# A change to a kernel

A Trainium2 kernel in raw Bass. Each change is traced through the code before it is run; then its result is given, and at the end why.

## The inputs

From the reference program:

~~~python
kernel_name = 'mk_gnn_preln_d1_gnn_r32_9c816e'
~~~

The reference program's inputs, by name, type and shape:

~~~text
x: float32 [3125, 128]
src: int32 [103125]
dst: int32 [103125]
edge_attr_16: float32 [103125, 16]
L0_gnn_W1: float32 [5, 256, 256]
L0_gnn_B1: float32 [5, 256]
L0_gnn_BNW: float32 [5, 256]
L0_gnn_BNB: float32 [5, 256]
L0_gnn_W2: float32 [5, 128, 256]
L0_gnn_B2: float32 [5, 128]
L0_gnn_EW: float32 [5, 128, 16]
L0_gnn_EB: float32 [5, 128]
~~~

## The kernel

This version passes the check below. Parts that the changes do not touch are left out, as marked.

~~~python
import concourse.bass as bass
from concourse import mybir
from contextlib import ExitStack
P = 128
N_NODES, D = 3125, 128
N_EDGES, EDGE_F = 103125, 16
HID = 2 * D
LAYERS = 5
EPS = 1e-5
NODE_TILES = -(-N_NODES // P)
LAST_ROWS = N_NODES - (NODE_TILES - 1) * P
REC = 1 + EDGE_F
# ... lines 13 to 15 left out
COLS = 25 * 7 * SC
STRIPS = COLS // SC
GROUPS = COLS // GW
CHUNKS = 7
CW = COLS // CHUNKS
# ... lines 21 to 28 left out
CNT_BANKS = 3
# ... lines 30 to 35 left out
BLOCKS = 1 + -(-(GROUPS - BLOCK0) // GB)
KEYG = BLOCK0 + (BLOCKS - 1) * GB
# ... lines 38 to 40 left out
ROW_TILES = 33
RUN = 11
TILES = ROW_TILES * NODE_TILES
STEPS = -(-(-(-N_EDGES // P)) // RUN)
DW = 40
LEAD = 6
ATTR_PARTS = ((0, 2), (2, 4), (4, 9), (9, 16), (16, 25))
DST_ROWS = (13, 12)
ACT_FIRST, ACT_STEPS, ACT_RUN = 18, 28, 4
ACT_ROWS, MIDDLE, ACT_FAR = 2 * RUN + 1, DW // 2, 200.0
ACT_PARTS = RUN * ACT_STEPS // ACT_RUN
ORDER = -(-N_EDGES // P)
# ... lines 53 to 57 left out
UW = 4 * P
TERMS = 6
SK = TERMS * REC
PIECES = 2
# ... lines 62 to 68 stand in the diff
FIRST_UNITS = 4
ACT_RELUS, DVE_RELUS = 12, 2
LN_SCALE = 1024.0
TOP = 2.0 ** 14
ALU = mybir.AluOpType
ACT = mybir.ActivationFunctionType
F32, BF16, FP16, I32 = mybir.dt.float32, mybir.dt.bfloat16, mybir.dt.float16, mybir.dt.int32
AX = mybir.AxisListType
W1A, W2T, B1, BNW, BNB, B2 = 0, 256, 512, 514, 516, 518
# ... lines 78 to 84 stand in the diff
ds = bass.ds
STAGE, DST_AT, TAB_AT, X_AT, ATTR_AT = 616, 1640, 1706, 1772, 2028
SUMS_AT, SQUARES_AT, SHIFT_AT, NORM_AT = 7, 20, 34, 36
BOUNDS_TILE = 14
KEYS_OUT_AT, KEYS_IN_AT = 3, 6
PICK_AT, OV_KEYS_AT, CHECK_AT = 32, 45, 74
# ... lines 91 to 95 left out
    def __init__(self, engine, sem, base=0):
        self.engine, self.sem, self.base, self.n = engine, sem, base, 0
    def then(self, ins):
        self.n += 1
        ins.then_inc(self.sem, 1)
        self.engine.wait_ge(self.sem, self.base + self.n)
# ... lines 102 to 104 left out
    return 0 if b == 0 else BLOCK0 + (b - 1) * GB
def block_of(u):
    return 0 if u < STRIPS0 else 1 + (u - STRIPS0) // (GB // SG)
def starts_strip(b):
# ... lines 109 to 114 stand in the diff
    return u // PAIR + sum(at <= u for at in OV_AT)
def overflow_batch(c):
    return OV_AT[c] // PAIR + sum(at < OV_AT[c] for at in OV_AT)
def last_counted(n):
# ... lines 119 to 122 left out
def overflow_at(c):
    return OV_AT[c] + sum(at < OV_AT[c] for at in OV_AT)
def window_of(i, q):
    return P * (i // 3) + 43 * (i % 3) + 4 * q - 17
def last_step(c):
    return max(i for i in range(STEPS) if window_of(i, 0) < (c + 1) * CW)
# ... lines 129 to 131 left out
def vector_steps(i):
    return sum(act_index(j) is None for j in range(i))
def step_strip(i):
    return max(i - LEAD, 0)
# ... lines 136 to 142 left out
def gin_program(nc, x, first, dst_lin, pair_lin, order, dst_win, src, dst, attr, consts, wpack, mpack, dst_act, pattern, ones_row, out,
                rest_dram, starts, picks, keys_dram):
    assert COLS % CHUNKS == 0 and CW % SC == 0 and CHUNKS % 2 == 1 and UNITS % 2 == 1
    assert SG * AW <= 512 and PAD_TILES % BATCH == 0 and TILES * P >= N_EDGES and STEPS * RUN <= TILES
    with ExitStack() as whole:
        def sem(name):
            return whole.enter_context(nc.semaphore(name))
        def sb(ctx, name, shape, dt):
            return ctx.enter_context(nc.sbuf_tensor(name, shape, dt))
        banks = [whole.enter_context(nc.psum_tensor(f"bank{i}", [P, 512], F32)) for i in range(8)]
        adj_t = sb(whole, "adj", [P, NODE_TILES * COLS], BF16)
        adj = adj_t[:, :].rearrange("p (k c) -> p k c", k=NODE_TILES)
# ... lines 155 to 159 left out
        cst = sb(whole, "const_rows", [P, C_COLS], F32)
# ... lines 161 to 189 left out
        def edge_weight_pieces(V, steps, mt, bank):
            m_a, m_b = cst[0:SK, M_A:M_A + 1], cst[0:SK, M_B:M_B + 1]
            steps.then(V.tensor_copy(m6[:, :], bank[0:SK, 0:HID]))
            steps.then(V.scalar_tensor_tensor(mt[:, :], m6[:, :], m_a, bank[0:SK, 0:HID], ALU.mult, ALU.add))
            steps.then(V.tensor_copy(m6[:, :], mt[:, :]))
            steps.then(V.scalar_tensor_tensor(mt[:, :], m6[:, :], m_b, mt[:, :], ALU.mult, ALU.add))
# ... lines 196 to 198 left out
        def bound_parts(V, steps, uw, ab, ub):
# ... lines 200 to 202 left out
            steps.then(V.scalar_tensor_tensor(ub, ab[:, 0:2], float(N_NODES) ** 0.5, ab[:, 2:4], ALU.mult, ALU.add))
            steps.then(absolute(V, parts, w2))
            V.tensor_tensor(parts, parts, ub.unsqueeze(2).to_broadcast([P, 2, D]), ALU.mult).then_inc(uw_done, 1)
        def bounds(pe, l, ones, uw, bank):
            pe.wait_ge(uw_done, l + 1)
            for h in range(2):
                last = nc.tensor.matmul(bank[:, 0:D], ones, uw[:, h * P:(h + 1) * P], start=(h == 0), stop=(h == 1))
            last.then_inc(bound, 1)
        def scale_of_bound(V, dve, steps, row, bank, l):
            steps.then(absolute(V, row[:, 0, :], wp[:, B2:B2 + D]))
            dve.wait_ge(bound, l + 1)
            steps.then(V.scalar_tensor_tensor(row[:, 1, :], row[:, 0, :], 1e-30, bank[:, 0:D], ALU.max, ALU.add))
            steps.then(V.tensor_scalar(row[:, 2, :].bitcast(I32), row[:, 1, :].bitcast(I32), 0x7F800000, None, ALU.bitwise_and))
            steps.then(V.reciprocal(row[:, 3, :], row[:, 2, :]))
        def scale_weights(V, steps, row):
# ... lines 218 to 221 left out
            steps.then(V.tensor_tensor(w2, w2, row[:, 0:1, :].to_broadcast([P, 2, D]), ALU.mult))
        def scale_back(V, steps, row):
            steps.then(V.tensor_scalar(row[:, 3, :], row[:, 2, :], 1.0 / TOP, None, ALU.mult))
            steps.then(V.tensor_tensor(row[:, 1, :], row[:, 3, :], ident[:, :], ALU.mult))
# ... lines 226 to 234 stand in the diff
            diag_b = sb(ctx, "diag_b", [SK, SK], BF16)
            thr = sb(ctx, "thr", [P, BLOCKS + 1], F32)
            count1 = sb(ctx, "count_firsts", [P, BLOCKS], F32)
            count2 = sb(ctx, "count_in_row", [P, BLOCKS], F32)
            row_i = sb(ctx, "row_index", [P, BLOCKS], I32)
            start_i = sb(ctx, "start_index", [P, BLOCKS], I32)
            ones = sb(ctx, "ones", [P, 1], F32)
            mt0 = sb(ctx, "edge_weights_f0", [SK, HID], F32)
            top = sb(ctx, "largest_excess", [CHUNKS, 8], F32)
            picked = sb(ctx, "picked", [CHUNKS, 5, OV], I32)
            pick_f = sb(ctx, "picked_start_and_first", [CHUNKS, 2, OV], F32)
            ov_col = sb(ctx, "picked_columns", [1, CHUNKS * OV], I32)
# ... lines 247 to 263 left out
            sums = agg0[:, 0:CW]
            at = CW
            dst_oh = agg0[:, at:at + DST_SLOTS * RUN * DW].rearrange("p (b x) -> p b x", b=DST_SLOTS)
            at += DST_SLOTS * RUN * DW
            piece = agg0[0:SK, at:at + CW // 2].bitcast(BF16)
            at += CW // 2
            iota_d = agg0[:, at:at + DW]
            assert at + DW <= 4 * CW and LO_AT >= 5 * CW
# ... lines 272 to 274 left out
            words = adj_t[:, :].bitcast(I32).rearrange("p (k w) -> p k w", k=NODE_TILES)
            wordsf = adj_t[:, :].bitcast(F32).rearrange("p (k w) -> p k w", k=NODE_TILES)
# ... lines 277 to 289 left out
            def row_st(b):
                return words[0:in_block(b), 2 * b, s0 + 2 * WIN_G:s0 + 2 * WIN_G + WIN]
            def hi_st(b):
                return words[0:in_block(b), 2 * b + 1, s0:s0 + WIN_G]
            def rel_st(b):
                return wordsf[0:in_block(b), 2 * b + 1, s0 + WIN_G:s0 + 2 * WIN_G]
            def lo_st(b):
                return adj[0:in_block(b), 2 * b + 1, STAGE + 4 * WIN_G:STAGE + 5 * WIN_G]
            def a_st(b):
                return adj[0:in_block(b), 2 * b + 1, STAGE + 5 * WIN_G:STAGE + 6 * WIN_G]
            def less_st(b):
                return wordsf[0:in_block(b), 2 * b + 1, s0:s0 + FIRSTS]
            def within_st(b):
                return wordsf[0:in_block(b), 2 * b + 1, s0 + WIN_G:s0 + WIN_G + WIN]
            first_i = words[:, 2 * BLOCKS, s0:s0 + FIRSTS]
            assert 2 * BLOCKS + 3 <= 21 and max(FIRSTS, 2 * WIN_G + WIN) <= 512 and STAGE + 1024 <= DST_AT
            def dst_st(h):
                return words[:, 2 * BLOCKS + 1 + h, s0:s0 + DST_ROWS[h] * ROW_TILES]
            half = adj_t[:, :].bitcast(FP16).rearrange("p (k c) -> p k c", k=NODE_TILES)
            win_dst = words[0:ACT_PARTS, 21, s0:s0 + ACT_RUN * P]
            win_key = half[0:ACT_PARTS, 22, STAGE:STAGE + ACT_RUN * P]
            win_square = half[0:ACT_PARTS, 22, STAGE + ACT_RUN * P:STAGE + 2 * ACT_RUN * P]
            windows = half[0:ACT_ROWS, 2 * BLOCKS, STAGE + 1024 - RUN * DW:STAGE + 1024]
            LONG, SHORT, SHORT_AT = 8, 3, STAGE + 1024 - 3 * P
            def key_row(s):
                if s < 2 * LONG:
                    return half[0:ACT_ROWS, 2 * BLOCKS + 1 + s // LONG, STAGE + s % LONG * P:STAGE + (s % LONG + 1) * P]
                r, at = divmod(s - 2 * LONG, SHORT)
                return half[0:ACT_ROWS, r, SHORT_AT + at * P:SHORT_AT + (at + 1) * P]
            long_rows = half[:, 2 * BLOCKS + 1:2 * BLOCKS + 3, STAGE:STAGE + LONG * P]
            short_rows = half[:, 0:(ACT_STEPS - 2 * LONG) // SHORT, SHORT_AT:SHORT_AT + SHORT * P]
            assert ACT_PARTS <= P and (ACT_STEPS - 2 * LONG) % SHORT == 0 and (ACT_STEPS - 2 * LONG) // SHORT <= 4
            def squares(k):
                return adj[:, 21 + k // 8, STAGE + k % 8 * D:STAGE + (k % 8 + 1) * D]
            rel_d = wordsf[:, :, DST_AT // 2:DST_AT // 2 + ROW_TILES]
            tab = wordsf[:, :, TAB_AT // 2:TAB_AT // 2 + ROW_TILES]
            x_st = wordsf[:, :, X_AT // 2:X_AT // 2 + D]
            attr_i = wordsf[:, :, ATTR_AT // 2:ATTR_AT // 2 + ROW_TILES * REC]
# ... lines 328 to 334 stand in the diff
            s_thr = sem("thresholds_made")
            s_lidx = sem("row_indices_made")
            s_row = [sem(f"row{b}_loaded") for b in range(BLOCKS)]
            s_start = sem("starts_made")
            s_pair = [sem(f"pairs{b}_loaded") for b in range(BLOCKS)]
            s_chain = sem("dve_chain")
            s_key = sem("keys_made")
            s_tr = sem("keys_transposed")
            s_kout = sem("keys_out")
            s_iota = sem("iotas_made")
            s_ident0 = sem("ident_zeroed")
            s_ident = sem("ident_made")
            s_tab = sem("tile_firsts_made")
# ... lines 348 to 353 stand in the diff
            s_sum = sem("ln_sums")
            s_minus = sem("ln_minus_mean")
            s_attr = [sem(f"attr_rows{m}_loaded") for m in range(len(ATTR_PARTS))]
            s_x = sem("x_loaded")
# ... lines 358 to 362 left out
            s_doh = sem("dst_onehots_made")
# ... lines 364 to 369 left out
            s_step = sem("attr_step_summed")
# ... lines 371 to 390 left out
            cnt_ps, att_ps, stack_ps, agg0_ps = banks[0:CNT_BANKS], banks[3:5], banks[5], banks[6:8]
# ... lines 392 to 416 left out
            with nc.Block() as block:
                @block.sync
                def _(sp):
# ... lines 420 to 431 left out
                    sp.dma_start(cst[:, :], consts).then_inc(l_c, 16)
# ... lines 433 to 446 left out
                    sp.wait_ge(s_start, BLOCKS)
# ... lines 448 to 451 left out
                    sp.wait_ge(s_sdram, 16 * BLOCKS)
                    sp.wait_ge(s_step, 3 * SPARE_ROWS)
# ... lines 454 to 459 left out
                    sp.wait_ge(s_key, 2 * (BLOCKS + 1))
                    sp.wait_ge(s_kout, 2 * (BLOCKS + 1))
                    for h in range(2):
                        sp.dma_start(order_st(h), order[:, h * (ORDER // 2):(h + 1) * (ORDER // 2) + 1]).then_inc(s_order, 16)
                    for c in range(CHUNKS):
# ... lines 465 to 467 left out
                        sp.dma_start(adj[UPPER:UPPER + LAST_ROWS, NODE_TILES - 1, c * CW:(c + 1) * CW],
                                     adj[0:LAST_ROWS, NODE_TILES - 1, c * CW:(c + 1) * CW]).then_inc(s_copy, 16)
                    sp.wait_ge(s_copy, 16 * CHUNKS)
                @block.gpsimd
                def _(pool):
# ... lines 473 to 507 left out
                    def low_piece(i):
                        pool.wait_ge(s_hi, i + 1)
                        nc.gpsimd.tensor_tensor(units(hp, i)[:, :, 1, :], units(x_st, i), units(hp, i)[:, :, 0, :],
                                                ALU.subtract).then_inc(hp_done, 1)
                    def add_overflow(c):
                        if c == 0:
                            pool.wait_ge(s_pcol, 16)
                        cols = [pool.value_load(ov_col[0:1, n:n + 1], min_val=c * CW, max_val=(c + 1) * CW - GW)
                                for n in range(c * OV, (c + 1) * OV)]
                        pool.wait_ge(s_ev, max(strip_at((c + 1) * CSTRIPS - 1), overflow_at(c)) + 1)
                        for i, col in enumerate(cols):
                            nc.gpsimd.tensor_tensor(adj[:, :, ds(col, GW)], adj[:, :, ds(col, GW)],
                                                    ov_st[:, i * AW:(i + 1) * AW].rearrange("p (k m) -> p k m", m=GW),
                                                    ALU.add).then_inc(s_ov, 1)
# ... lines 522 to 524 left out
                    nc.gpsimd.memset(bad[:, :], 0.0).then_inc(s_chk0, 1)
# ... lines 526 to 529 left out
                    for b in range(2, BLOCKS):
                        rows(b)
                    for b in range(2, BLOCKS):
                        pairs(b)
                    for u in range(STRIPS):
                        if u == PICK_AT:
                            pool.wait_ge(s_step, 3 * SPARE_ROWS)
                            nc.gpsimd.iota(iota_g, [[1, CHUNK_GROUPS]], base=0, channel_multiplier=0,
                                           allow_small_or_imprecise_dtypes=True).then_inc(s_thr, 1)
                            overflow_pairs()
                        if u >= NORM_AT + 4 and (u - NORM_AT) % 4 == 0 and (u - NORM_AT) // 4 < UNITS:
                            low_piece((u - NORM_AT) // 4 - 1)
# ... lines 542 to 547 stand in the diff
                    V = nc.vector
                    steps = Steps(dve, s_chain)
                    def dst_one_hots(i):
                        if act_index(i) is not None:
                            return
                        if i >= DST_SLOTS:
                            dve.wait_ge(s_step, i - DST_SLOTS + 1)
                        k, t = i // 3, (i % 3) * RUN
                        V.tensor_tensor(dst_oh[:, i % DST_SLOTS, :].rearrange("p (q w) -> p q w", q=RUN),
                                        iota_d.unsqueeze(1).to_broadcast([P, RUN, DW]),
                                        rel_d[:, k, t:t + RUN].unsqueeze(2).to_broadcast([P, RUN, DW]),
                                        ALU.is_equal).then_inc(s_doh, 1)
                    def rows_before(b):
                        return V.tensor_scalar(less_st(b), first_i[0:in_block(b), :], thr[0:in_block(b), b:b + 1], None,
                                               ALU.is_lt, ALU.add, accum_out=count1[0:in_block(b), b:b + 1])
# ... lines 563 to 565 left out
                    def block_starts(b):
                        n = in_block(b)
                        dve.wait_ge(s_row[b], 16)
                        steps.then(V.tensor_scalar(within_st(b), row_st(b), thr[0:n, b:b + 1], None, ALU.is_lt, ALU.add,
                                                   accum_out=count2[0:n, b:b + 1]))
                        V.scalar_tensor_tensor(start_i[0:n, b:b + 1], count1[0:n, b:b + 1], float(WIN),
                                               count2[0:n, b:b + 1], ALU.mult, ALU.add).then_inc(s_start, 1)
                    def make_keys(pair, hi, rel, lo, a, firsts):
                        V.tensor_scalar(hi, pair[:, :, 0], 7, 3, ALU.logical_shift_right, ALU.logical_shift_left)
                        for cut, first_dst in firsts:
                            last = V.tensor_scalar(rel[:, cut], pair[:, cut, 1], first_dst, -1.0, ALU.subtract, ALU.max)
                        steps.then(last)
                        V.scalar_tensor_tensor(lo, hi, -float(P // STEP), pair[:, :, 0], ALU.mult, ALU.add).then_inc(s_key, 1)
                        V.scalar_tensor_tensor(a, rel, float(GW), hi, ALU.min, ALU.add).then_inc(s_key, 1)
# ... lines 580 to 583 left out
                    def pick_overfull():
                        dve.wait_ge(s_ranges, 32)
                        dve.wait_ge(s_thr, 3)
                        dve.wait_ge(s_chk0, 1)
# ... lines 588 to 601 left out
                        V.tensor_scalar(pick_col, pick_j, float(GW), thr[0:CHUNKS, BLOCKS:BLOCKS + 1], ALU.mult,
                                        ALU.add).then_inc(s_pick, 1)
# ... lines 604 to 641 left out
                    for u in range(STRIPS):
                        for c in range(CHUNKS):
                            if u == OV_AT[c]:
                                dve.wait_ge(s_kout, 2 * (BLOCKS + 1))
                                one_hots(overflow_batch(c), KEYG + c * OV, OV)
                        if u % PAIR == 0:
                            strips = min(PAIR, STRIPS - u)
                            dve.wait_ge(s_kout, 2 * (block_of(u + strips - 1) + 1))
                            one_hots(batch_at(u), SG * u, strips * SG)
                        if u + LEAD < STEPS:
                            dst_one_hots(u + LEAD)
                        if u == 0:
                            dve.wait_ge(l_c, 16)
                            dve.wait_ge(s_ident, 1)
                            V.tensor_scalar(diag_a[:, :], ident[0:SK, 0:SK], cst[0:SK, S_A:S_A + 1], None, ALU.mult)
                            V.tensor_scalar(diag_b[:, :], ident[0:SK, 0:SK], cst[0:SK, S_B:S_B + 1], None,
                                            ALU.mult).then_inc(s_diag_m, 1)
                        if u == 1:
                            dve.wait_ge(s_win, 16)
                            for j in range(ACT_RUN):
                                last = V.tensor_scalar(win_key[:, j * P:(j + 1) * P], win_dst[:, j * P:(j + 1) * P],
                                                       cst[0:ACT_PARTS, ACT_BASE + j:ACT_BASE + j + 1], ACT_FAR, ALU.subtract,
# ... lines 664 to 667 left out
                        for b in range(1, BLOCKS):
                            if u == starts_strip(b):
                                block_starts(b)
                            if u == keys_strip(b):
# ... lines 672 to 674 left out
                        if u == OV_KEYS_AT:
# ... lines 676 to 678 left out
                            steps.then(V.reciprocal(ln_inv, ln_sd))
                            steps.then(V.tensor_scalar(ln_rstd, ln_inv, LN_SCALE, None, ALU.mult))
                            V.tensor_tensor(ln_shift, ln_minus, ln_rstd, ALU.mult).then_inc(s_sh, 1)
                        if u == NORM_AT + 4 * UNITS + 1:
# ... lines 683 to 704 stand in the diff
                    dve.wait_ge(l_wp, 16)
                    w1 = wp[:, W1A:W1A + HID]
                    V.tensor_scalar(w1, w1, 1.0 / LN_SCALE, None, ALU.mult).then_inc(w1_scaled, 1)
                    dve.wait_ge(s_cnt, strip_at(STRIPS - 1) + 1)
                    bound_parts(V, steps, uw0, ab0, ub0)
                    dve.wait_ge(m_ps, 1)
                    edge_weight_pieces(V, steps, mt0, stack_ps)
# ... lines 712 to 715 left out
                def _(pe):
# ... lines 717 to 719 left out
                    def transposes(b):
                        pe.wait_ge(s_key, 2 * b + 2)
                        if b >= 1:
                            pe.wait_ge(s_kout, 2 * b)
                        bank = agg0_ps[0]
                        if b < BLOCKS:
# ... lines 726 to 749 left out
                    def attr_step(i):
                        if act_index(i) is None:
                            pe.wait_ge(s_doh, vector_steps(i) + 1)
# ... lines 753 to 758 left out
                        for q in range(RUN):
                            t = (i % 3) * RUN + q
                            c0 = window_of(i, q)
                            for c in range(CHUNKS):
# ... lines 763 to 772 left out
                                last = nc.tensor.matmul(att_ps[c % 2][g * GROUP_COLS:g * GROUP_COLS + REC, a - c * CW:b - c * CW],
                                                        attr_i[:, k, t * REC:(t + 1) * REC],
                                                        dst_oh[:, i % DST_SLOTS, q * DW + a - c0:q * DW + b - c0],
                                                        start=False, stop=True, skip_group_check=True)
                        last.then_inc(s_step, 1)
# ... lines 778 to 780 left out
                    def distances(s):
# ... lines 782 to 787 left out
                        nc.tensor.matmul(agg0_ps[1][:, 0:RUN * DW], key_row(s), windows, start=True, stop=True,
# ... lines 789 to 792 left out
                    for n in range(WARM_START):
                        nc.tensor.matmul(agg0_ps[1][:, 0:P], iota_lo[:, :], iota_lo[:, :], start=True, stop=True)
                    for i in range(LEAD):
                        attr_step(i)
                    transposes(0)
                    for u in range(STRIPS):
# ... lines 799 to 801 left out
                        for b in range(1, BLOCKS):
                            if u == keys_strip(b) + 1:
                                transposes(b)
                        if u == OV_KEYS_AT + 1:
                            transposes(BLOCKS)
                        counts(strip_at(u), batch_at(u), u % PAIR * SG, SG, u)
                        if u + LEAD < STEPS:
# ... lines 809 to 814 stand in the diff
                                if c >= 1:
                                    pe.wait_ge(s_s6, c)
                                stack(CW).then_inc(s_stk, 1)
                            if u == step_strip(last_step(c)) + 4:
                                pe.wait_ge(s_diag_m, 1)
                                pe.wait_ge(s_pc, 2 * c + 1)
                                take_off(diag_a, CW).then_inc(s_stk, 1)
                            if u == step_strip(last_step(c)) + 6:
                                pe.wait_ge(s_pc, 2 * c + 2)
                                take_off(diag_b, CW).then_inc(s_stk, 1)
# ... lines 825 to 831 stand in the diff
                                pe.wait_ge(s_ov, OV * (c + 1))
                                pe.wait_ge(hp_done, UNITS)
                                if c >= 2:
                                    pe.wait_ge(s_agg0_ev, c - 1)
                            if k == NODE_TILES - 1:
                                pe.wait_ge(s_copy, 16 * (c + 1))
                            last = agg0_products(k, c, agg0_ps[c % 2], k == NODE_TILES - 1)
# ... lines 839 to 843 left out
                    edge_weight_product(pe, stack_ps).then_inc(m_ps, 1)
                    pe.wait_ge(s_ov, OV * CHUNKS)
                    pe.wait_ge(s_agg0_ev, c - 1)
                    for k in range(NODE_TILES):
                        if k == BOUNDS_TILE:
                            bounds(pe, 0, ones[:, 0:1].to_broadcast([P, P]), uw0, cnt_ps[0])
                        if k == NODE_TILES - 1:
                            pe.wait_ge(s_copy, 16 * CHUNKS)
                        last = agg0_products(k, c, agg0_ps[c % 2], k == NODE_TILES - 1)
                    last.then_inc(s_agg0, 1)
                    for n in range(WARM_TAIL):
                        nc.tensor.matmul(att_ps[1][:, 0:CW], adj[:, 0, 0:P], adj[:, 0, 0:CW], start=True, stop=True)
                @block.scalar
                def _(act):
                    def keys_out(b):
                        act.wait_ge(s_tr, b + 1)
                        for n, out in enumerate((key_lo, key_a)):
                            if b < BLOCKS:
                                src_ps = agg0_ps[0][:, n * GB:n * GB + in_block(b)]
                                nc.scalar.activation(out[:, base_of(b):base_of(b) + in_block(b)],
                                                     src_ps.unsqueeze(2).to_broadcast([P, in_block(b), 2]),
                                                     ACT.Copy).then_inc(s_kout, 1)
                            else:
                                src_ps = agg0_ps[0][:, n * GB:n * GB + OV * CHUNKS].rearrange("p (i c) -> p c i", i=OV)
                                nc.scalar.activation(out[:, KEYG:KEYG + OV * CHUNKS].rearrange("p (c i) t -> p c i t", i=OV),
                                                     src_ps.unsqueeze(3).to_broadcast([P, CHUNKS, OV, 2]),
                                                     ACT.Copy).then_inc(s_kout, 1)
                    def act_one_hots(i):
                        act.wait_ge(s_dist, act_index(i) + 1)
                        act.wait_ge(s_step, i - DST_SLOTS + 1)
                        nc.scalar.activation(dst_oh[:, i % DST_SLOTS, :], agg0_ps[1][:, 0:RUN * DW], ACT.Relu).then_inc(s_aoh, 1)
# ... lines 875 to 880 left out
                    def normalise(k):
                        nc.scalar.activation(x_st[:, k, :], x_st[:, k, :], ACT.Relu, bias=ln_shift[:, k:k + 1],
                                             scale=ln_rstd[:, k:k + 1]).then_inc(s_y, 1)
# ... lines 884 to 893 left out
                    for u in range(STRIPS):
# ... lines 895 to 905 left out
                        if act_index(u + LEAD + 1) is not None:
                            act_one_hots(u + LEAD + 1)
                        if u == KEYS_OUT_AT:
                            act.wait_ge(s_keys, 1)
                            act.wait_ge(s_lidx, 3)
                            for m, part in enumerate((win_key, win_square)):
                                act.dma_start(keys_dram[m].rearrange("q (a x) -> (q a) x", x=ACT_RUN * P), part).then_inc(s_kst, 16)
                            act.dma_start(windows, pattern).then_inc(s_kld[0], 16)
                        if u == KEYS_IN_AT:
                            act.wait_ge(s_kst, 32)
                            load_keys(0, long_rows, 0, 2 * LONG, 2)
                            act.wait_ge(s_key, 4)
                            load_keys(1, short_rows, 2 * LONG, ACT_STEPS, (ACT_STEPS - 2 * LONG) // SHORT)
                        for b in range(1, BLOCKS):
                            if u == keys_strip(b) + 1:
                                keys_out(b)
                        if u == OV_KEYS_AT + 1:
                            keys_out(BLOCKS)
                        for c in range(CHUNKS):
                            at = u - step_strip(last_step(c))
                            if at == 1:
# ... lines 927 to 929 left out
                                nc.scalar.activation(sums, att_ps[c % 2][:, 0:CW], ACT.Copy).then_inc(s_sums, 1)
                            if at == 3:
# ... lines 932 to 934 left out
                                stacked_out(piece, CW).then_inc(s_pc, 1)
                            if at == 5:
                                act.wait_ge(s_stk, 3 * c + 2)
                                stacked_out(piece, CW).then_inc(s_pc, 1)
# ... lines 939 to 944 stand in the diff
                            nc.scalar.activation(x_st[:, k, :], x_st[:, k, :], ACT.Copy, accum_out=ln_sum[:, k:k + 1]
                                                 ).then_inc(s_sum, 1)
                            if k == NODE_TILES - 1:
                                act.wait_ge(s_sum, NODE_TILES)
                                nc.scalar.activation(ln_minus, ln_sum, ACT.Copy, scale=-1.0 / D).then_inc(s_minus, 1)
                        for k in ln_tiles(u, SQUARES_AT):
# ... lines 951 to 953 left out
                            nc.scalar.activation(squares(k), x_st[:, k, :], ACT.Square, bias=ln_minus[:, k:k + 1],
                                                 accum_out=ln_sq[:, k:k + 1]).then_inc(s_mv, 1)
                            if k == NODE_TILES - 1:
                                act.wait_ge(s_mv, NODE_TILES)
                                nc.scalar.activation(ln_sd, ln_sq, ACT.Sqrt, bias=cst[:, EPSC:EPSC + 1], scale=1.0 / D
# ... lines 959 to 1006 left out
            with nc.If(general > 0):
                with nc.Block() as block:
                    @block.sync
                    def _(sp):
# ... lines 1011 to 1027 left out
                        sp.dma_start(adj[UPPER:UPPER + LAST_ROWS, NODE_TILES - 1, :],
                                     adj[0:LAST_ROWS, NODE_TILES - 1, :]).then_inc(s_gcopy, 16)
                        sp.wait_ge(s_gcopy, 32)
                        with sp.Fori(0, CHUNKS) as c:
                            with sp.Fori(0, NODE_TILES) as k:
                                sp.wait_ge(s_gfree, c * NODE_TILES + k + 1)
                                sp.dma_start(rest_view(0, CW), rest_dram[:, ds(k * COLS + c * CW, CW)]).then_inc(s_gload, 16)
# ... lines 1035 to 1042 left out
                    def _(dve):
                        V = nc.vector
                        dve.wait_ge(s_gset, 1)
                        with dve.Fori(0, STRIPS) as u:
# ... lines 1047 to 1068 left out
                            V.tensor_scalar(g_first, g_first, float(SC), None, ALU.add).then_inc(s_gnext, 1)
# ... lines 1070 to 1078 left out
                    def _(pe):
# ... lines 1080 to 1110 left out
                        with pe.Fori(0, CHUNKS) as c:
# ... lines 1112 to 1121 left out
                            with pe.Fori(0, NODE_TILES - 1) as k:
                                both(k, adj[:, ds(k, 1), ds(c * CW, CW)].rearrange("p a c -> p (a c)"))
                                pe.wait_ge(s_gload, (c * NODE_TILES + k + 1) * 16)
                                both(k, rest_view(0, CW)).then_inc(s_gfree, 1)
                            single(adj[:, NODE_TILES - 1, ds(c * CW, CW)])
                            pe.wait_ge(s_gload, (c + 1) * (NODE_TILES * 16))
                            single(rest_view(0, CW)).then_inc(s_gfree, 1)
# ... lines 1129 to 1132 left out
                    def _(act):
# ... lines 1134 to 1143 left out
                        with act.Fori(0, CHUNKS) as c:
                            act.wait_ge(s_gagg, c + 1)
                            nc.scalar.activation(agg0[:, ds(c * CW, CW)], agg0_ps[0][:, 0:CW], ACT.Copy).then_inc(s_gagg_ev, 1)
        with ExitStack() as ctx:
# ... lines 1148 to 1151 left out
            ones = sb(ctx, "ones2", [P, P], F32)
# ... lines 1153 to 1156 left out
            sd, rstd, scale, ub, minus_w = (small[:, a:a + 2] for a in range(8, 18, 2))
# ... lines 1158 to 1218 left out
            with nc.Block() as block:
# ... lines 1220 to 1348 left out
                def _(act):
# ... lines 1350 to 1353 left out
                    def evac_h1(l, c, h):
                        act.wait_ge(st_done, l * len(HALVES) + half_at(c, h) + 1)
                        nc.scalar.activation(h1[:, h, columns(c)], w1_bank(c, h), ACT.Identity,
                                             bias=wp[:, B1 + h:B1 + h + 1]).then_inc(h1_ev, 1)
# ... lines 1358 to 1361 left out
                    def deviation(l, h):
                        act.wait_ge(mv_done, 2 * l + h + 1)
                        nc.scalar.activation(sd[:, h:h + 1], mv[:, h, 1:2], ACT.Sqrt, bias=cst[:, EPSC:EPSC + 1]).then_inc(sd_done, 1)
                    def relu(h, a, b):
                        v = h1[:, h, a:b]
                        nc.scalar.activation(v, v, ACT.Relu, bias=shift[:, h, 0:1], scale=scale[:, h:h + 1]).then_inc(relu_done, 1)
                    def relu_bank(c, h):
                        nc.scalar.activation(h1[:, h, columns(c)], w1_bank(c, h), ACT.Relu, bias=shift[:, h, 1:2],
                                             scale=scale[:, h:h + 1]).then_inc(relu_done, 1)
                    def high_piece(l, u):
                        act.wait_ge(t_done, l * UNITS + u + 1)
                        nc.scalar.activation(hp_view(u, 0), unit_view(0, u), ACT.Relu).then_inc(hi_done, 1)
# ... lines 1374 to 1410 left out
                def _(pool):
                    nc.gpsimd.memset(ones[:, :], 1.0).then_inc(ones_done, 1)
                @block.vector
                def _(dve):
# ... lines 1415 to 1429 left out
                    def bn(l, h, steps):
# ... lines 1431 to 1439 left out
                        V.tensor_tensor(scale[:, one], rstd[:, one], wp[:, BNW + h:BNW + h + 1], ALU.mult).then_inc(bn_ready, 1)
                        V.scalar_tensor_tensor(shift[:, h, :], minus[:, h, :], rstd[:, one],
                                               wp[:, BNB + h:BNB + h + 1].to_broadcast([P, 2]), ALU.mult,
                                               ALU.add).then_inc(bn_ready, 1)
# ... lines 1444 to 1460 left out
                    def add_bias(l, u):
                        k, r = tiles_of(u), rows_of(u)
                        dve.wait_ge(w2_done, l * UNITS + u + 1)
                        V.tensor_tensor(unit_view(0, u), w2_view(u),
                                        wp[0:r, B2:B2 + D].unsqueeze(1).to_broadcast([r, k, D]), ALU.add).then_inc(t_done, 1)
                    def low_piece(l, u):
                        dve.wait_ge(hi_done, l * UNITS + u + 1)
                        low = hp_view(u, 1) if u < UNITS - 1 else half_of(1).unsqueeze(1)
                        V.scalar_tensor_tensor(low, unit_view(0, u), 0.0, hp_view(u, 0), ALU.max,
                                               ALU.subtract).then_inc(hp_done, 1)
                    def residual(l, u):
                        k, r = tiles_of(u), rows_of(u)
                        dve.wait_ge(t_done, l * UNITS + u + 1)
                        V.tensor_tensor(unit_view(1, u), unit_view(0, u), x_res[0:r, 4 * u:4 * u + k, :],
                                        ALU.add).then_inc(o_done, 1)
# ... lines 1476 to 1502 left out
def kernel(x, src, dst, edge_attr_16, L0_gnn_W1, L0_gnn_B1, L0_gnn_BNW, L0_gnn_BNB, L0_gnn_W2, L0_gnn_B2,
# ... lines 1504 to 1514 left out
    rec = np.ones((N_EDGES, REC), np.float32)
# ... lines 1516 to 1522 left out
    far = np.full(ORDER * P + 1, FAR, np.int32)
    far[:N_EDGES] = np.asarray(dst)
    order = np.stack([far[p * ORDER:(p + 1) * ORDER + 1] for p in range(P)])
    tiles = np.array([window_of(t // RUN, t % RUN) + DW // 2 for t in range(TILES)], np.int32).repeat(P)
# ... lines 1527 to 1542 left out
    consts = np.zeros((P, C_COLS), np.float32)
    for t, (s_piece, m_piece) in enumerate(((0, 0), (0, 1), (0, 2), (1, 0), (1, 1), (2, 0))):
        rows = slice(t * REC, (t + 1) * REC)
        consts[t * REC, PLUS1] = 1.0
        consts[rows, S_A] = -1.0 if s_piece >= 1 else 0.0
        consts[rows, S_B] = -1.0 if s_piece >= 2 else 0.0
        consts[rows, M_A] = -1.0 if m_piece >= 1 else 0.0
        consts[rows, M_B] = -1.0 if m_piece >= 2 else 0.0
# ... lines 1551 to 1556 stand in the diff
                        for q in range(RUN) for a in range(ACT_STEPS // ACT_RUN)])
    for q in range(RUN):
        for n, i in enumerate(act_steps):
            consts[q * (ACT_STEPS // ACT_RUN) + n // ACT_RUN, ACT_BASE + n % ACT_RUN] = window_of(i, q) + MIDDLE
    column = np.arange(DW) - MIDDLE
    pattern = np.zeros((ACT_ROWS, RUN, DW), np.float16)
# ... lines 1563 to 1565 left out
    arrays = {
# ... lines 1567 to 1569 left out
        "dst": by_tile(dst, -1, np.arange(N_NODES)), "attr": attr, "consts": consts, "wpack": wpack, "mpack": mpack,
        "dst_act": dst_act, "pattern": pattern.reshape(ACT_ROWS, RUN * DW), "ones_row": np.ones((1, ACT_STEPS * P), np.float16),
# ... lines 1572 to 1582 left out
~~~

## The check

Each version is built for the chip and then run in the instruction-level simulator with its race detector on. The run must end, and the outputs must be finite and agree with the reference within bounds. A version can fail by a data race, a semaphore race, a deadlock, NaN or inf, wrong values, a read of memory that it has not written, or a refusal by the build. The simulator fills memory that was never written with NaN and refuses most reads of bytes that still belong to an earlier tile.

## Change 1, to the kernel above

~~~diff
--- before.py
+++ after.py
@@ -62,7 +62,7 @@
 UPPER = 64
 LW = 504
 WIDTHS = [min(LW, N_NODES - c * LW) for c in range(CHUNKS)]
-WARM_START, WARM_TAIL = 45, 4
+WARM_START, WARM_TAIL, WARM_STEP = 45, 4, 2
 LATE = 4
 HALVES = [(c, h) for c in range(LATE) for h in range(2)] + [(c, h) for h in range(2) for c in range(LATE, CHUNKS)]
 EVICTED = 2 * LATE + 1
@@ -78,7 +78,7 @@
 WP_COLS = 646
 W1B, EWB = 0, 256
 MP_COLS = 256 + SK
-PLUS1, S_A, S_B, M_A, M_B, EPSC, ZERO, ACT_BASE, STACK = 0, 1, 2, 3, 4, 5, 6, 7, 7 + ACT_RUN
+PLUS1, S_A, S_B, M_A, M_B, EPSC, ZERO, LAST, ACT_BASE, STACK = 0, 1, 2, 3, 4, 5, 6, 7, 8, 8 + ACT_RUN
 GROUP_COLS = 32
 COL_GROUPS = P // GROUP_COLS
 C_COLS = STACK + SK
@@ -109,6 +109,10 @@
     return b + 6 if b >= 2 else -1
 def keys_strip(b):
     return 2 * b + 14 if b >= 2 else 3
+def moves_keys(u):
+    return u == OV_KEYS_AT + 1 or any(u == keys_strip(b) + 1 for b in range(1, BLOCKS))
+def blocks_moved(u):
+    return 1 + sum(keys_strip(b) + 1 < u for b in range(1, BLOCKS)) + (OV_KEYS_AT + 1 < u)
 def strip_at(u):
     return u + sum(at <= u for at in OV_AT)
 def batch_at(u):
@@ -226,9 +230,7 @@
             V.tensor_reduce(inv[:, 0:1], row[:, 1, :], AX.X, ALU.add).then_inc(w2_scaled, 1)
         with ExitStack() as ctx:
             key_a = sb(ctx, "key_a", [P, KEYS, 2], BF16)
-            off = sb(ctx, "last_column", [P, 1], F32)
-            at_least = sb(ctx, "not_negative", [P, 3], F32)
-            bad = sb(ctx, "bad", [P, 5], F32)
+            bad = sb(ctx, "bad", [P, 7], F32)
             iota_a = sb(ctx, "iota_a", [P, AP], BF16)
             iota_lo = sb(ctx, "iota_lo", [P, P], BF16)
             diag_a = sb(ctx, "diag_a", [SK, SK], BF16)
@@ -328,7 +330,7 @@
             ln_sum, ln_minus, ln_sq, ln_sd, ln_inv, ln_rstd, ln_shift = (tab[:, :, n] for n in range(7))
             def order_st(h):
                 return words[:, h, ATTR_AT // 2:ATTR_AT // 2 + ORDER // 2 + 1]
-            moved = wordsf[:, 2, ATTR_AT // 2:ATTR_AT // 2 + ORDER // 2]
+            moved = [words[:, 2 + h, ATTR_AT // 2:ATTR_AT // 2 + ORDER // 2] for h in range(2)]
             beyond = wordsf[:, :, ATTR_AT // 2 + ORDER // 2 + 1:ATTR_AT // 2 + ORDER // 2 + 1 + ROW_TILES]
             assert ORDER // 2 + 1 + ROW_TILES <= ROW_TILES * REC
             s_first = sem("firsts_loaded")
@@ -348,6 +350,8 @@
             s_dst = sem("dst_loaded")
             s_order = sem("order_loaded")
             s_chk0 = sem("checks_zeroed")
+            s_moved = sem("order_steps_made")
+            s_off = sem("excesses_summed")
             s_bad = sem("bad_counted")
             s_all = sem("bad_summed")
             s_flag = sem("flag_made")
@@ -542,6 +546,12 @@
                         for c in range(CHUNKS):
                             if u == max((c + 1) * CSTRIPS - 1, OV_AT[c]):
                                 add_overflow(c)
+                        if u == CHECK_AT:
+                            pool.wait_ge(s_order, 32)
+                            pool.wait_ge(s_step, STEPS)
+                            for h in range(2):
+                                nc.gpsimd.tensor_tensor(moved[h], order_st(h)[:, 1:], order_st(h)[:, 0:ORDER // 2],
+                                                        ALU.subtract).then_inc(s_moved, 1)
                     pool.wait_ge(s_ov, OV * CHUNKS)
                 @block.vector
                 def _(dve):
@@ -683,22 +693,10 @@
                             dve.wait_ge(s_hi, UNITS)
                             V.tensor_tensor(half_of(1), x_st[0:LAST_ROWS, NODE_TILES - 1, :], half_of(0),
                                             ALU.subtract).then_inc(hp_done, 1)
-                        if u == CHECK_AT:
-                            dve.wait_ge(s_order, 32)
-                            dve.wait_ge(s_step, STEPS)
-                            steps.then(V.tensor_scalar(beyond, rel_d, 0.0, None, ALU.add, ALU.max, accum_out=off[:, :]))
-                            steps.then(V.tensor_scalar(beyond, rel_d, 0.0, None, ALU.add, ALU.min, accum_out=at_least[:, 2:3]))
-                        for h in range(2):
-                            if u == CHECK_AT + 1 + h:
-                                steps.then(V.tensor_tensor(moved, order_st(h)[:, 1:], order_st(h)[:, 0:ORDER // 2],
-                                                           ALU.subtract))
-                                steps.then(V.tensor_scalar(moved, moved, 0.0, None, ALU.add, ALU.min,
-                                                           accum_out=at_least[:, h:h + 1]))
-                        if u == CHECK_AT + 3:
-                            steps.then(V.tensor_scalar(bad[:, 1:2], off[:, :], float(DW), None, ALU.is_ge))
-                            steps.then(V.tensor_reduce(off[:, :], at_least[:, :], AX.X, ALU.min))
-                            steps.then(V.tensor_scalar(bad[:, 0:1], off[:, :], 0.0, None, ALU.is_lt))
-                            V.tensor_reduce(bad[:, 4:5], bad[:, 0:4], AX.X, ALU.add).then_inc(s_bad, 1)
+                        if u == CHECK_AT + 4:
+                            dve.wait_ge(s_chk0, 1)
+                            dve.wait_ge(s_off, 4)
+                            V.tensor_reduce(bad[:, 6:7], bad[:, 0:6], AX.X, ALU.add).then_inc(s_bad, 1)
                         if u == CHECK_AT + 8:
                             dve.wait_ge(s_all, 1)
                             V.tensor_scalar(flag[:, :], stack_ps[0:1, 0:1], 0.5, None, ALU.is_ge).then_inc(s_flag, 1)
@@ -809,6 +807,10 @@
                             attr_step(u + LEAD)
                         if act_index(u + LEAD + 1) is not None:
                             distances(act_index(u + LEAD + 1))
+                        if u + LEAD < STEPS and not moves_keys(u):
+                            pe.wait_ge(s_kout, 2 * blocks_moved(u))
+                            for n in range(WARM_STEP):
+                                nc.tensor.matmul(agg0_ps[0][:, 0:CW], iota_lo[:, :], adj[:, 0, 0:CW], start=True, stop=True)
                         for c in range(CHUNKS):
                             if u == step_strip(last_step(c)) + 2:
                                 pe.wait_ge(s_sums, c + 1)
@@ -825,7 +827,7 @@
                         if u == CHECK_AT + 6:
                             pe.wait_ge(s_bad, 1)
                             pe.wait_ge(s_s6, CHUNKS)
-                            nc.tensor.matmul(stack_ps[0:1, 0:1], bad[:, 4:5], ones[:, :], start=True, stop=True,
+                            nc.tensor.matmul(stack_ps[0:1, 0:1], bad[:, 6:7], ones[:, :], start=True, stop=True,
                                              skip_group_check=True).then_inc(s_all, 1)
                         for c, k in agg0_steps(u):
                             if k == 0:
@@ -939,6 +941,20 @@
                             if at == 7:
                                 act.wait_ge(s_stk, 3 * c + 3)
                                 stacked_out(s6[:, c * CW:(c + 1) * CW], CW).then_inc(s_s6, 1)
+                        if u == CHECK_AT:
+                            act.wait_ge(s_doh, vector_steps(STEPS))
+                            act.wait_ge(s_step, STEPS)
+                            act.wait_ge(s_chk0, 1)
+                            act.wait_ge(s_key, 2 * (BLOCKS + 1))
+                            nc.scalar.activation(beyond, rel_d, ACT.Relu, bias=cst[:, LAST:LAST + 1],
+                                                 accum_out=bad[:, 0:1]).then_inc(s_off, 1)
+                            act.wait_ge(s_off, 1)
+                            nc.scalar.activation(beyond, rel_d, ACT.Relu, scale=-1.0, accum_out=bad[:, 1:2]).then_inc(s_off, 1)
+                        for h in range(2):
+                            if u == CHECK_AT + 2 + h:
+                                act.wait_ge(s_moved, h + 1)
+                                nc.scalar.activation(moved[h].bitcast(F32), moved[h], ACT.Relu, scale=-1.0,
+                                                     accum_out=bad[:, 4 + h:5 + h]).then_inc(s_off, 1)
                         for k in ln_tiles(u, SUMS_AT):
                             if k == 0:
                                 act.wait_ge(s_x, 32)
@@ -1551,6 +1567,7 @@
         for g in range(COL_GROUPS):
             consts[g * GROUP_COLS:g * GROUP_COLS + REC, STACK + t * REC:STACK + (t + 1) * REC] = np.eye(REC)
     consts[:, EPSC] = EPS
+    consts[:, LAST] = -(DW - 1.0)
     act_steps = [ACT_FIRST + 2 * n for n in range(ACT_STEPS)]
     own_dst = tiles.reshape(TILES, P)
     dst_act = np.stack([np.concatenate([own_dst[i * RUN + q] for i in act_steps[a * ACT_RUN:(a + 1) * ACT_RUN]])
~~~

### Trace

1. Inventory, in diff order.
 - `WARM_STEP` = 2 is new.
 - `LAST` = 7 is inserted, so `ACT_BASE` becomes 8 and `STACK` 8 + ACT_RUN.
 - `moves_keys` and `blocks_moved` are new helpers.
 - `off` and `at_least` go away; `bad` grows to 7 columns.
 - `moved` becomes two int32 views, rows 2 and 3 of the attribute staging.
 - `s_moved` and `s_off` are new semaphores.
 - Pool makes the order differences at u = 74.
 - The DVE check block becomes one reduce at u = 78.
 - PE gains two warm matmuls per strip into `agg0_ps[0]`, reading `iota_lo` and `adj[:, 0, 0:CW]`.
 - The flag matmul reads `bad[:, 6:7]`.
 - ACT gains two activations at u = 74 and one each at u = 76 and 77.
 - `consts[:, LAST]` is filled on the host.

2. Constant columns. Does `LAST` collide? Indices 0 to 6 are as before, 7 is LAST, 8 to 11 are ACT_BASE plus its four columns, and STACK starts at 12. `C_COLS = STACK + SK` follows. The fills use the names. `consts[:, LAST] = -(DW - 1.0)` = -39, so `Relu(rel - 39)` is positive exactly when rel ≥ 40, as the old `is_ge` DW asked of integer values. Consistent.

3. Pool differences. `moved[h]` = `order_st(h)[:, 1:] - order_st(h)[:, 0:ORDER // 2]`; ORDER = 806, so both sides are 403 wide. All three operands are int32 in SBUF, for which the Trainium skill's GPSIMD page gives an exact add path; the operands here are indices that stay small enough for fp32 as well. Rows 0 and 1 are the sources, rows 2 and 3 the results. The waits are `s_order` 32 and `s_step` STEPS, so PE's reads of the attributes are over. ACT reads `moved[h]` after `s_moved` ≥ h + 1. The two increments come from one engine for two disjoint rows; whether their completion can swap does not matter to the finding below.

4. ACT check. `beyond` starts after ORDER // 2 + 1 in the row, so it is clear of `order_st` and `moved`. The first activation increments `s_off`, the second waits for it before rewriting `beyond`. `bad` was zeroed under `s_chk0`, which ACT waits for. `accum_out` targets are columns 0, 1, 4 and 5. `s_off` reaches 4, and DVE waits for exactly 4 at u = 78 before `V.tensor_reduce(bad[:, 6:7], bad[:, 0:6], ...)`. Columns 2 and 3 are left for the pick code, whose lines are partly left out. The PE reads column 6 after `s_bad`. Pool at u = 74 waits only for PE work at strips below 68, so no cycle appears here.

5. Warm matmuls, the guard. STEPS = ceil(806 / 11) = 74, so `u + LEAD < STEPS` holds for u = 0 to 67. At u = 0, `moves_keys(0)` is false since `keys_strip(1) + 1` = 4. `blocks_moved(0)` = 1, so PE waits `s_kout` ≥ 2: block 0's two copies out are done. At u = 5 the count is 2 and the wait is 4, after `keys_out(1)`. At u = 4 the warm step is skipped. Bank 6 is therefore not being read by ACT `keys_out` when a warm matmul writes it. A later `transposes(b)` follows on the same queue, whose matmuls start and complete in program order by the TensorE page. The bank side holds for keys.

6. Could a warm matmul clear an open accumulation in bank 6? Chunk 0's products wait `hp_done` UNITS, the last of which is issued by DVE at u = `NORM_AT + 4 * UNITS + 1`, late in the warm range if UNITS is 7 (36 + 29 = 65). `agg0_steps` is left out, so the first product strip is not established. This stays open and does not carry the verdict.

7. Warm matmuls, the moving operand. `adj[:, 0, 0:CW]` is columns 0 to CW of node tile 0. Who writes them before u = 0? CW = COLS / 7 = 25 * SC, that is 25 strips. The bytes are the counts of strips 0 to 24, copied from the count banks after each `counts(...)`; `add_overflow(0)` waits for `s_ev` of strip `CSTRIPS - 1` before adding into that chunk, which fits. Does staging fill them? `STAGE` = 616 is the lowest printed staging column; with CW at most 512 (it is one matmul's width in a 512-column bank) the staging lies wholly above it. So no printed staging writes columns 0 to CW.

8. First trip. At u = 0 PE issues `counts(strip_at(0), ...)`, then `attr_step(6)`, then waits `s_kout` ≥ 2, then the warm matmul. Counts of strip 1 stand after this matmul on PE's queue, so columns SC to CW cannot have been written by the evacuation: 24 of the 25 strips are not yet counted. Could some wait delay the read? The only wait the block adds is `s_kout`, which speaks of `key_lo` and `key_a`, not of adj. A memset of adj could sit in left-out lines; none is printed, and the counts overwrite every column, so nothing printed calls for one. The read is of never-written SBUF on every schedule.

9. Same read, ordering. Strip 0's evacuation writes columns 0 to SC once `s_cnt` rises. PE does not wait `s_ev` for strip 0 before reading those columns, and the count banks' reuse (CNT_BANKS = 3) could only tie PE to older strips. At u = 10 strip 10's write is likewise unordered with the read; a later strip's write is ordered behind it through the later counts. From u around 28 the evacuations are covered, but `add_overflow(0)` on Pool then writes adj with no `s_ov` wait before the warm read. This is a data race as well.

10. Do the earlier warm forms share it? `WARM_START` uses `iota_lo` for both operands, and `WARM_TAIL` reads adj after all counts and overflow. Only the new one reads adj ahead of its writers. The result in bank 6 is discarded by a later `start=True`, so wrong output values are not the route.

11. Weighing. The check rewrite holds as far as printed. The warm matmul at u = 0 reads SBUF columns that no printed instruction has written, certain from PE's own order; the same instruction also races strip 0's evacuation. The unwritten read ranks first, the race second. The forecast is a failure on the read of unwritten memory, with the data race as the close alternative.

Verdict before the run: it reads memory that it has not written, or goes out of bounds (chance of passing: 6 in 100).

### Result

The version read memory that it had not written, or went out of bounds.

~~~text
RuntimeError: Attempt to read data for sbuf tensor adj (id: 6) accessed memory that's partially uninitialized
~~~

## Trying a fix

Step 8: the tensor `adj` in the message is the warm matmul's `adj[:, 0, 0:CW]` at u = 0. A repair must supply an operand that is already written and stable; `iota_lo`, as in `WARM_START`, also removes step 9's race. Seven 128-column streams replace two of CW.

~~~diff
--- before.py
+++ after.py
@@ -63,5 +63,5 @@
 LW = 504
 WIDTHS = [min(LW, N_NODES - c * LW) for c in range(CHUNKS)]
-WARM_START, WARM_TAIL, WARM_STEP = 45, 4, 2
+WARM_START, WARM_TAIL, WARM_STEP = 45, 4, 7
 LATE = 4
 HALVES = [(c, h) for c in range(LATE) for h in range(2)] + [(c, h) for h in range(2) for c in range(LATE, CHUNKS)]
@@ -811,5 +811,5 @@
                             pe.wait_ge(s_kout, 2 * blocks_moved(u))
                             for n in range(WARM_STEP):
-                                nc.tensor.matmul(agg0_ps[0][:, 0:CW], iota_lo[:, :], adj[:, 0, 0:CW], start=True, stop=True)
+                                nc.tensor.matmul(agg0_ps[0][:, 0:P], iota_lo[:, :], iota_lo[:, :], start=True, stop=True)
                         for c in range(CHUNKS):
                             if u == step_strip(last_step(c)) + 2:
~~~

The warm step then reads only `iota_lo`, which PE has already read in the `WARM_START` loop, so neither the unwritten read nor the race on `adj` remains. Its bank and its `s_kout` wait stay as they were. The remaining risks are a chunk 0 product that opens bank 6 before u = 67, which a warm write would spoil, and a fault in the rewritten check that the early stop hid. Both look less likely than a pass. Chance of passing: 80 in 100.

The patched version passed the check.

The run confirms that the warm matmul's moving operand was the fault and that nothing it hid fails the check; the patched version was not run on a chip. The patch cures the unwritten read, and the race with it. It adds no wait. It gives up the shape of the filler: `WARM_STEP` goes from 2 to 7, each matmul 128 columns wide. That count was not tested alone, and the check does not need it.

## Why change 1 failed

The rule comes from the check: a plain matmul's read of memory never written is refused, even where the product is thrown away. Before the change the printed part of PE's strip loop held no filler matmul: `WARM_START` takes both operands from `iota_lo`, and `WARM_TAIL` reads `adj` only after the last products. That the first warm matmul is the read that was refused is likely, as the message names no instruction.

On a chip the stale bytes would only make discarded sums: what the warm matmul leaves in bank 6 is discarded by a later `start=True` (step 10), so nothing there reaches a result. The checker alone objects; a chip run is not run.

The trace in hindsight. Step 8 decided it, on PE's own order at u = 0. Recounted: STEPS = 74, the last warm strip 67, ORDER = 806, waits of 2 at u = 0 and 4 at u = 5, 36 + 29 = 65. The missing initial fill of `adj` in steps 7 and 8 rested on left-out lines; the message settles it for part of the columns read. "From u around 28" in step 9 leans on unprinted evacuation code. Step 6's doubt about bank 6 is settled for the simulator: the patched version keeps `start=True` writes into that bank at the same strips. The race named in step 9 was never reported by a run; the patched version lacks it, since its warm matmul no longer reads `adj`. Step 4 says that Pool at u = 74 waits only for PE work; that is false, since it also waits for `s_order`, whose DMAs SP issues after key waits. Those keys are copied out by u = 46, so this makes no cycle. The exact path that step 3 names is for an add, while the code subtracts, and its fallback of small values rests on the unprinted `FAR`. The check rewrite of steps 3 and 4 stands in the patched version unchanged and passed with it.

To carry over. When filler matmuls are added to keep the TensorEngine busy, check on every trip of the loop, beginning with the first, that every column of their operands is already written and that the read is ordered with every write of those columns, even though the product is thrown away.
